# A change to a kernel

A Trainium2 kernel in raw Bass. Each change is traced through the code before it is run; then its result is given, and at the end why.

## The inputs

From the reference program:

~~~python
kernel_name = 'mk_xattn_ffn_d4_seqx_r8_6072d8'
~~~

The reference program's inputs, by name, type and shape:

~~~text
x: float32 [4, 512, 128]
ctx_1024: float32 [4, 32, 128]
mask_B_ik0: int32 [4]
mask_Bx1xSxS2_bk1: bool [4, 1, 512, 32]
L0_xattn_Wq: float32 [128, 512]
L0_xattn_Wk: float32 [128, 512]
L0_xattn_Wv: float32 [128, 512]
L0_xattn_Wo: float32 [512, 128]
L0_xattn_bo: float32 [128]
L0_ffn_gate_w: float32 [8, 128]
L0_ffn_gate_b: float32 [8]
L0_ffn_expert_bias: float32 [8]
L0_ffn_w1: float32 [8, 128, 512]
L0_ffn_b1: float32 [8, 512]
L0_ffn_w2: float32 [8, 512, 128]
L0_ffn_b2: float32 [8, 128]
L1_xattn_Wq: float32 [128, 128]
L1_xattn_Wk: float32 [128, 128]
L1_xattn_Wv: float32 [128, 128]
L1_xattn_Wo: float32 [128, 128]
L1_ffn_gate: float32 [128, 16]
L1_ffn_W1: float32 [16, 128, 256]
L1_ffn_b1: float32 [16, 256]
L1_ffn_W2: float32 [16, 256, 128]
L1_ffn_b2: float32 [16, 128]
L2_xattn_Wq: float32 [128, 128]
L2_xattn_bq: float32 [128]
L2_xattn_Wk: float32 [128, 128]
L2_xattn_bk: float32 [128]
L2_xattn_Wv: float32 [128, 128]
L2_xattn_bv: float32 [128]
L2_xattn_Wo: float32 [128, 128]
L2_xattn_bo: float32 [128]
L2_ffn_fast_b: float32 [16, 16]
L2_ffn_w_fc: float32 [512, 128]
L2_ffn_w_proj: float32 [128, 512]
L2_ffn_u: float32 [512, 16]
L2_ffn_v: float32 [16, 128]
L2_ffn_gate: float32 []
L3_xattn_Wq: float32 [128, 128]
L3_xattn_Wk: float32 [128, 128]
L3_xattn_Wv: float32 [128, 128]
L3_xattn_Wo: float32 [128, 128]
L3_ffn_signatures_raw: float32 [64, 128]
L3_ffn_knot_values: float32 [8]
L3_ffn_temperature: float32 [1]
L3_ffn_compress_w1: float32 [128, 32]
L3_ffn_compress_b1: float32 [32]
L3_ffn_compress_w2: float32 [32, 2]
L3_ffn_compress_b2: float32 [2]
L3_ffn_spline_w1: float32 [64, 2, 16]
L3_ffn_spline_b1: float32 [64, 16]
L3_ffn_spline_w2: float32 [64, 16, 1]
L3_ffn_spline_b2: float32 [64, 1]
L3_ffn_directions: float32 [64, 128]
L3_ffn_norm_gamma: float32 [128]
L3_ffn_norm_beta: float32 [128]
L3_ffn_output_scale: float32 [1]
~~~

## The kernel

This version passes the check below. Parts that the changes do not touch are left out, as marked.

~~~python
from contextlib import ExitStack
import concourse.bass as bass
from concourse import mybir
F32 = mybir.dt.float32
F32R = mybir.dt.float32r
U8 = mybir.dt.uint8
I32 = mybir.dt.int32
ALU = mybir.AluOpType
ACT = mybir.ActivationFunctionType
AX_X = mybir.AxisListType.X
P = 128
B, S, D = 4, 512, 128
W = S // P
SK = 32
H0, DH0, KW = 8, 64, 8
H, DH = 16, 8
HC = 4
VC = HC * DH + HC
EPS = 1e-5
BIG = 3.0e38
MOE = {1: (8, 4), 3: (16, 2)}
TOPK = {1: 1, 3: 3}
NEG3 = -1.0e9 * DH ** 0.5
KNOTS = 8
CL, TPC = 8, 8
NT = CL * TPC
T = B * W
GT = 4
# ... lines 29 to 34 stand in the diff
REGION = T
GRID = 16
TAB = 4 * GRID + 1 + D
COMP = 32
def build(nc, A, out):
    ctx = ExitStack()
    with ctx:
        def sb(name, cols, parts=P, dt=F32):
            return ctx.enter_context(nc.sbuf_tensor(name, [parts, cols], dt))
        def sem(name):
            return ctx.enter_context(nc.semaphore(name))
        def tile_of_(buf, i, n):
            return buf[:, i * n:(i + 1) * n]
        x = sb("x", B * S)
        bank = [ctx.enter_context(nc.psum_tensor(f"bank{i}", [P, 512], F32)) for i in range(8)]
        xT_ps, s_ps, e_ps, o_ps, y_ps = bank[0], bank[2:4], bank[4:6], [bank[6], bank[1]], bank[7]
        ident = sb("ident", P)
        ones = sb("ones", P)
        onerow = sb("onerow", P, parts=1)
        mask16 = sb("mask16", H)
        mask4 = sb("mask4", HC)
        desc = sb("desc", 16)
# ... lines 57 to 67 left out
        b2all = sb("b2all", 16 * P)
        wk0, wv0, wq0T, wo0 = (b2all[:, i * 512:(i + 1) * 512] for i in range(4))
# ... lines 70 to 104 left out
        b1 = {l: sb(f"b1_{l}", MOE[l][0] * MOE[l][1]) for l in MOE}
# ... lines 106 to 132 left out
        at_list = sb("at_list", 64, parts=1, dt=I32)
        es_late = sb("es_late", 72, parts=1, dt=I32)
        zero = sb("zero", GT * P)
        wall = sb("wall", 2 * 4096)
        WHALF = 4096
        w1s = {1: [e_sb[:, 0:512], e_sb[:, 512:1024], eT[:, 0:512], eT[:, 512:1024]], 3: [tile_of_(e_sb, i, 256) for i in range(4)]}
        xsT = on
        hT = r5
        h_sb = sb("h_sb", 2 * 4 * S)
        xs, ys = h_sb[:, 0:BODY * P], h_sb[:, BODY * P:2 * BODY * P]
# ... lines 143 to 243 left out
        s_xs = [sem(f"s_xs{r}") for r in range(2)]
        s_xt = sem("s_xt")
        s_xc = sem("s_xc")
        s_wc = sem("s_wc")
        s_hh = sem("s_hh")
        s_hr = sem("s_hr")
        s_my = sem("s_my")
        s_yb = sem("s_yb")
        s_ys = [sem(f"s_ys{r}") for r in range(2)]
# ... lines 253 to 259 left out
        s_ev = sem("s_ev")
        s_n7 = sem("s_n7")
        s_gm7 = sem("s_gm7")
        s_p7 = sem("s_p7")
        s_out = sem("s_out")
        def tile_of(buf, i, n=P):
            return buf[:, i * n:(i + 1) * n]
        def score_bank(b):
            return bank[2 + b]
        def hidden_bank(b):
            return bank[(1, 6, 7, 0)[b]]
        def one_bank(b):
            return bank[(6, 7, 0, 6)[b]]
        def table_bank(w):
            return bank[(3, 4, 5, 1, 2, 7, 6, 0)[w // 2]]
        def rank_bank(l, b):
            return bank[6] if l == 1 else bank[(0, 3, 4, 5)[b]]
        res_before = {0: 0, 2: 4, 4: 8, 5: 12, 6: 16}
        att_before = {2: 0, 4: 4, 6: 8}
        moe_before = {1: 0, 3: 4}
        tile_before = {1: 0, 3: SLOT_TILES[1]}
        gather_before = {1: 0, 3: 16 * T * TOPK[1]}
# ... lines 282 to 287 stand in the diff
            return bank[7]
        NR = 17 * REGION
        rowbuf = nc.dram_tensor("rowbuf", (NR * P, D), F32, kind="Internal").ap()
        loads = {}
        block = ctx.enter_context(nc.Block())
        @block.sync
        def _(sp):
            def load(s, dst, src):
                sp.dma_start(dst, src).then_inc(s, 16)
                loads[s.name] = loads.get(s.name, 0) + 16
            def rows(src, n=P):
                return src.partition_broadcast(n)
            load(s_c0, ident[:, :], A["ident"])
            load(s_c0, ctxT[:, :], A["ctxT"])
            load(s_c0, peT[:, :], A["peT"])
            load(s_c0, wk0[:, :], A["L0_xattn_Wk"])
            load(s_c0, wv0[:, :], A["L0_xattn_Wv"])
            load(s_c0, wq0T[:, :], A["wq0T"])
            load(s_c1, wo0[:, :], A["wo0"])
            load(s_c1, bo_row[0][:, :], A["bo0"])
            load(s_c1, desc[:, :], A["desc"])
            load(s_c1, tri[:, :], A["tri"])
# ... lines 310 to 326 left out
            load(s_ca, bo4[:, :], rows(A["bo4"]))
# ... lines 328 to 332 left out
            load(s_cm, gb[:, :], rows(A["L0_ffn_gate_b"]))
            load(s_cm, eb[:, :], rows(A["L0_ffn_expert_bias"]))
            load(s_cm, b1[1][:, :], A["b1_1"])
            load(s_cm, b1[3][:, :], A["b1_3"])
            load(s_c5, wfc[:, :].rearrange("p (c f) -> p c f", c=4),
                 A["L2_ffn_w_fc"].rearrange("(c p) f -> p c f", p=P))
            load(s_c5, wpj[:, :], A["L2_ffn_w_proj"])
            load(s_c5, fbT[:, :], A["fbT"])
            load(s_c5, v5[:, :], A["L2_ffn_v"])
            load(s_c5, u5T[:, :], A["uT"])
            load(s_c5, gate5[:, :], rows(A["gate5"]))
            load(s_c7, raw[:, :], A["rawT"])
            load(s_c7, cw1[:, :], A["L3_ffn_compress_w1"])
            load(s_c7, cb1[:, :], A["cb1"])
            load(s_c7, cw2[:, :], A["L3_ffn_compress_w2"])
            load(s_c7, cb2[:, :], rows(A["L3_ffn_compress_b2"]))
            load(s_c7, table[:, :], A["table"])
            load(s_c7, knots[:, :], rows(A["L3_ffn_knot_values"]))
            load(s_c7, temp[:, 0:1], rows(A["L3_ffn_temperature"]))
            load(s_c7, oscale[:, :], rows(A["L3_ffn_output_scale"]))
            load(s_c7, gamma[:, :], rows(A["L3_ffn_norm_gamma"]))
            load(s_c7, beta[:, :], rows(A["L3_ffn_norm_beta"]))
            sp.wait_ge(s_set, 8)
            NZ = 16 * P
            def clear(l, i):
                load(s_zero[l], rowbuf[i * NZ:(i + 1) * NZ].rearrange("(p a r) f -> p a (r f)", p=P, r=GT),
# ... lines 359 to 366 stand in the diff
                sp.dma_start(tile_of(xs, u), rowbuf[bass.ds(at * P, P)]).then_inc(s_xs[u // GT], 16)
            def tile_store(at, u):
                sp.dma_start(rowbuf[bass.ds(at * P, P)], tile_of(ys, u)).then_inc(s_ys[u // GT], 16)
            for l in MOE:
                E, C = MOE[l]
                tb = tile_before[l]
                if l == 1:
                    load(s_wall, wall[:, 0:E * C * P].rearrange("p (e f) -> p e f", e=E), A[f"w1_{l}"].rearrange("e p f -> p e f"))
                    load(s_wall, wall[:, WHALF:WHALF + E * C * P].rearrange("p (e f) -> p e f", e=E), A[f"w2_{l}"].rearrange("e p f -> p e f"))
                    sp.wait_ge(s_pp, 8)
                else:
                    load(s_wall, wall[:, 0:E * C * P].rearrange("p (e f) -> p e f", e=E), A[f"w1_{l}"].rearrange("e p f -> p e f"))
                    load(s_wall, wall[:, WHALF:WHALF + E * C * P].rearrange("p (e f) -> p e f", e=E), A[f"w2_{l}"].rearrange("e p f -> p e f"))
                load(s_b2l, b2all[:, 0:E * P], rows(A["L0_ffn_b2" if l == 1 else "L1_ffn_b2"].rearrange("e f -> (e f)")))
                if l == 1:
                    for i in range(9, 17):
                        clear(3, i)
                sp.wait_ge(s_es, 1 if l == 1 else 2)
                now = tiles_of(0)
# ... lines 386 to 402 stand in the diff
                else:
                    sp.wait_ge(s_o7, b - 1)
                sp.dma_start(out[b].rearrange("(w p) f -> p w f", p=P),
                             tile_of(y7, b, S).rearrange("p (w f) -> p w f", w=W)).then_inc(s_out, 16)
            sp.wait_ge(s_out, 16 * B)
        @block.gpsimd
        def _(pool):
            nc.gpsimd.memset(mhalf[:, :], -0.5).then_inc(s_set, 1)
            nc.gpsimd.memset(onerow[:, :], 1.0).then_inc(s_set, 1)
            nc.gpsimd.memset(ones[:, :], 1.0).then_inc(s_res, 1)
            nc.gpsimd.memset(vZ[:, :], 0.0).then_inc(s_set, 1)
            nc.gpsimd.memset(neg3[:, :], NEG3).then_inc(s_set, 1)
            nc.gpsimd.memset(cap6[:, :], BIG).then_inc(s_set, 1)
            nc.gpsimd.memset(zero[:, :], 0.0).then_inc(s_set, 1)
            nc.gpsimd.memset(gsel[:, :], 0.0).then_inc(s_set, 1)
            nc.gpsimd.memset(es_late[:, :], 0).then_inc(s_set, 1)
            pool.wait_ge(s_set, 8)
            pool.wait_ge(s_res, 1)
            def power(n):
                pool.wait_ge(s_var, n + 1)
                if n:
                    pool.wait_ge(s_xn, n)
# ... lines 425 to 428 left out
            def scatter(l, b, part):
                pool.wait_ge(s_slot, (b + 1) if l == 1 else B + b + 1)
                if b == 0 and part == 0:
                    pool.wait_ge(s_zero[l], loads[s_zero[l].name])
                for w in (2 * part, 2 * part + 1):
                    for k in range(TOPK[l]):
                        t = b * W + w
                        nc.gpsimd.indirect_dma_start(rowbuf[0:MOE[l][0] * REGION * P], bass.IndirectOffsetOnAxis(slots[:, k * T + t:k * T + t + 1], 0), tile_of(xn_all, t), None).then_inc(s_sc_x, 16)
            def gather(l, b, first, last):
                K = TOPK[l]
                if first == 0:
                    for r in range(2):
                        groups = sum(1 for g in range(READY[l][b] // GT) if g % 2 == r)
                        pool.wait_ge(s_ys[r], 16 * GT * (tile_before[l] // BODY + groups))
                for i in range(first, last):
                    c = i % K * T + b * W + i // K
                    nc.gpsimd.indirect_dma_start(tile_of(yg[l][b], i), None, rowbuf[0:MOE[l][0] * REGION * P], bass.IndirectOffsetOnAxis(slots[:, c:c + 1], 0)).then_inc(s_gat[b], 16)
# ... lines 446 to 452 left out
            for part in range(2):
                scatter(1, 0, part)
            power(7)
            for b in range(1, B):
                for part in range(2):
                    scatter(1, b, part)
# ... lines 459 to 470 left out
            for b in range(1, B):
                for part in range(2):
                    scatter(3, b, part)
# ... lines 474 to 533 left out
        def _(dve):
# ... lines 535 to 566 left out
            def keys0():
                dve.wait_ge(s_pp, 1)
                v.tensor_copy(kT0[:, :], bank[6][:, :]).then_inc(s_pv, 1)
            def values0():
# ... lines 571 to 573 left out
                for c in range(4):
                    for r in range(2):
                        i = v.tensor_copy(vz[64 * r:64 * r + 64, c, :, 2 * c + r, :],
                                          bank[1][64 * r:64 * r + 64, c * P:(c + 1) * P].rearrange("p (t j) -> p t j", j=KW))
                i.then_inc(s_pv, 1)
            def queries0():
                a0 = A0[:, :].rearrange("p (t h j) -> p h t j", h=H0, j=KW)
                for g in range(2):
                    dve.wait_ge(s_pp, 3 + g)
                    for h in range(4):
                        i = v.tensor_copy(a0[:, 2 * h + g], bank[2 + g][:, h * P:(h + 1) * P].rearrange("p (t j) -> p t j", j=KW))
                    i.then_inc(s_pv, 1)
            def out0(g):
                dve.wait_ge(s_pp, 5 + g)
                v.tensor_copy(VW0[0:64, g * 512:(g + 1) * 512], bank[4 + g][0:64, :]).then_inc(s_pv, 1)
# ... lines 589 to 602 left out
            def prepare(l, stage):
# ... lines 604 to 618 left out
                elif stage <= B:
# ... lines 620 to 648 left out
            def prepare5(stage):
# ... lines 650 to 652 left out
                elif stage == 1:
                    ternary(wfc, 0, 4)
                elif stage == 2:
                    dve.wait_ge(s_pp, 9)
                    v.tensor_copy(wfcT[:, :], bank[0][:, :])
                    scale_of(wpj, 0, 1)
                elif stage == 3:
                    ternary(wpj, 0, 1)
                elif stage == 4:
                    dve.wait_ge(s_pp, 10)
                    v.tensor_copy(wpjT[:, :], bank[1][:, :]).then_inc(s_pv, 1)
                    dve.wait_ge(s_pp, 11)
                    v.tensor_copy(t1[:, :], bank[0][0:16, 0:P]).then_inc(s_pv, 1)
                else:
                    dve.wait_ge(s_pp, 12)
                    v.scalar_tensor_tensor(wfcT[:, :], bank[1][:, :], gate5[:, 0:1], wfcT[:, :], ALU.mult, ALU.add).then_inc(s_pv, 1)
# ... lines 669 to 730 left out
            def gating(l, b):
                E = MOE[l][0]
# ... lines 733 to 735 left out
                if l == 1:
# ... lines 737 to 739 left out
                    v.tensor_tensor(tiles(gv), tiles(bank[1]), gb[:, :].unsqueeze(1).to_broadcast(w_), ALU.add).then_inc(s_gr, 1)
# ... lines 741 to 763 left out
            def route(l, b):
                E = MOE[l][0]
# ... lines 766 to 783 left out
            def slot_list(l):
                E, NS = MOE[l][0], SLOT_TILES[l]
                G = B * E
                def part(i, n=G):
                    return ab[0:NS, i * 64:i * 64 + n]
                def by_batch(i):
                    return part(i).rearrange("p (b e) -> p b e", b=B)
                rows, tiles, fresh, ends, hot = (part(i) for i in range(5))
                reached, table = ab[0:NS, 320:320 + 2 * G], r5[0:NS, 0:2 * G]
                total = part(7, B)
                wide = xn[0:NS, 0:G * 8]
                index, start, of = (segs[l][0:NS, i * G:(i + 1) * G] for i in range(3))
                v.tensor_tensor(rows.rearrange("p (b e) -> p b e", b=B), seen[0:NS, 0:G].rearrange("p (b e) -> p b e", b=B),
# ... lines 797 to 800 left out
                for h in range(2):
                    v.tensor_tensor(wide.rearrange("p (s m) -> p s m", m=8), rows.unsqueeze(2).to_broadcast([NS, G, 8]),
# ... lines 803 to 839 left out
                v.tensor_copy(es_late[:, 2:NS + 2], list_bank(l)[0:1, 0:NS])
                v.tensor_copy(at_list[:, 0:NS], list_bank(l)[0:1, 64:64 + NS]).then_inc(s_es, 1)
# ... lines 842 to 924 left out
            def period(l, t):
# ... lines 926 to 933 left out
                if l == 6 and t == 1:
                    stats_of(norm_no(6, 3), 3)
                first = 7 if l == 2 else 8
                if t >= first and (t - first) % W == 0 and t < first + T:
                    b = (t - first) // W
                    add_y(l, b)
                    stats_of(norm_no(l + 1, b), b)
            def add_experts(l, b):
                K = TOPK[l]
                dve.drain()
                dve.wait_ge(s_gat[b], landed[l])
                if l == 1:
                    v.tensor_tensor(tile_of(x, b, S), tile_of(x, b, S), yg[1][b], ALU.add)
                else:
                    for k in range(K):
                        add_choice(b, k)
            def add_choice(b, k):
                dve.drain()
                for w in range(W):
                    t = b * W + w
                    v.scalar_tensor_tensor(tile_of(x, t), tile_of(yg[3][b], w * TOPK[3] + k), gk[:, k * T + t:k * T + t + 1],
                                           tile_of(x, t), ALU.mult, ALU.add)
# ... lines 956 to 981 stand in the diff
                if l == 1:
                    dve.wait_ge(s_wall, 32)
                    dve.wait_ge(s_b2l, 16)
                else:
# ... lines 986 to 996 stand in the diff
                return values
            def beside(l, s):
                if l == 1:
                    if s in (3, 5, 9, 12, 16, 19):
                        prepare5((3, 5, 9, 12, 16, 19).index(s))
                    if s in (20, 22):
                        prepare7((s - 20) // 2)
                    if s == 21:
                        add_experts(1, 0)
                        stats_of(norm_no(2, 0), 0)
# ... lines 1007 to 1013 stand in the diff
                            add_choice(b, s - at)
                        if s == at + 3:
                            stats_of(norm_no(4, b), b)
            for stage in range(6):
                prepare(2, stage)
            moe(1)
            add_experts(1, 1)
            stats_of(norm_no(2, 1), 1)
            for t in range(-1, 16):
                period(2, t)
                if t == 11:
                    gating(3, 0)
                if t == 12:
                    route(3, 0)
            period(2, 17)
            gating(3, 1)
            route(3, 1)
            period(2, 19)
            gating(3, 2)
            route(3, 2)
            for stage in range(6):
# ... lines 1035 to 1094 left out
            def sigmoid(buf, count):
                dve.wait_ge(s_ex, count)
# ... lines 1097 to 1165 left out
            v.tensor_tensor(comp7[:, :].rearrange("p (w i) -> p w i", w=T), bank[2][:, 0:2 * T].rearrange("p (w i) -> p w i", w=T),
# ... lines 1167 to 1183 left out
        def _(act):
# ... lines 1185 to 1188 left out
            def copy_xT(n, dst):
                act.wait_ge(s_xT, n + 1)
                a.copy(dst, xT_ps[:, :]).then_inc(s_xnT, 1)
# ... lines 1192 to 1197 left out
            def w_copy(b):
                act.wait_ge(s_pP0, b + 1)
                a.copy(tile_of(pT0, b % 2, 512), e_ps[b % 2][0:64, :]).then_inc(s_pT0, 1)
# ... lines 1201 to 1216 left out
            def normed(l, b):
# ... lines 1218 to 1221 left out
                for w in range(W):
                    i = a.activation(tile_of(dst, w), tile_of(x, b * W + w), ACT.Identity, bias=nmr[:, w:w + 1], scale=rstd[:, w:w + 1])
                i.then_inc(s_xn, 1)
            def turned(l, b):
                n = norm_no(l, b)
                act.wait_ge(s_xT, n + 1)
                if l == 4:
                    a.activation(all_of(b), xT_ps[:, :], ACT.Identity, bias=ones[:, 0:1]).then_inc(s_xnT, 1)
                else:
                    a.copy(all_of(b), xT_ps[:, :]).then_inc(s_xnT, 1)
# ... lines 1232 to 1235 left out
            def copy(l, t):
                act.wait_ge(s_e, att_before[l] * W + t + 1)
                a.copy(tile_of(eT, t % 2, 512), e_ps[t % 2][:, :]).then_inc(s_eT, 1)
            def copy_o(l, b):
                act.wait_ge(s_oP, att_before[l] + b + 1)
                a.copy(oT[:, :], y_ps[:, :]).then_inc(s_oT, 1)
            def copy_logits(b):
                act.wait_ge(s_g, B + b + 1)
                a.copy(lg3[:, b * 64:(b + 1) * 64], xT_ps[:, 0:64]).then_inc(s_lg, 1)
            def period(l, t):
# ... lines 1246 to 1249 left out
                first = 10 if l == 2 else 11
                if t >= first and (t - first) % W == 0 and t < first + T:
                    turned(l + 1, (t - first) // W)
                if l == 2 and t >= 11 and t % W == 3:
                    copy_logits((t - 11) // W)
                if 0 <= t < T:
                    copy(l, t)
                if 0 <= t + 1 < T:
                    exp(l, t + 1)
                first = 5 if l == 2 else 6
                if t >= first and (t - first) % W == 0 and t < first + T:
                    copy_o(l, (t - first) // W)
                if l in TURNED and t in TURNED[l]:
                    normed(l, TURNED[l][t])
                if l == 6 and t == 2:
                    normed(6, 3)
                first = 8 if l == 2 else 9
                if t >= first and (t - first) % W == 0 and t < first + T:
                    normed(l + 1, (t - first) // W)
            def prepare(l, stage):
                i_l = AL.index(l)
                if stage == 0:
                    if l == 2:
                        act.wait_ge(s_ca, loads["s_ca"])
                    act.wait_ge(s_k, i_l + 1)
                    if l == 4:
                        a.activation(kT[:, :], key_bank(l, 0)[:, 0:P], ACT.Identity, bias=bk[:, 0:1]).then_inc(s_kT, 1)
                    else:
                        a.copy(kT[:, :], key_bank(l, 0)[:, 0:P]).then_inc(s_kT, 1)
                else:
                    b = stage - 1
                    act.wait_ge(s_a, 4 * i_l + b + 1)
                    a.copy(aB[l][:, b * 512:(b + 1) * 512], key_bank(l, b % 2)[:, :]).then_inc(s_aB, 1)
# ... lines 1283 to 1322 stand in the diff
            def gate_exp():
                act.wait_ge(s_gsub, 1)
                a.activation(gk[:, :], gk[:, :], ACT.Exp).then_inc(s_gexp, 1)
            act.wait_ge(s_cm, loads["s_cm"])
            for stage in range(5):
                prepare(2, stage)
            moe(1)
            for t in range(-1, 16):
                period(2, t)
            copy_o(2, 3)
            for b in (2, 3):
                normed(3, b)
                turned(3, b)
                copy_logits(b)
                for stage in range(5):
                    prepare(2 * b, stage)
            moe(3)
            def relu5(b):
                for c in range(4):
                    act.wait_ge(s_h5, b * 4 + (c + 1))
                    if b or c >= 2:
                        act.wait_ge(s_q5, b * 4 + (c - 1))
                    a.activation(tile_of(r5, c % 2, S), bank[2 + c][:, :], ACT.Relu).then_inc(s_r5, 1)
# ... lines 1346 to 1362 left out
            def tile_scores(b):
                act.wait_ge(s_sc, b + 1)
                a.copy(tile_of(sc7, b, W * (CL + NT)), score_bank(b)[:, 0:W * (CL + NT)]).then_inc(s_ev, 1)
            def exp7(hf, count):
                act.wait_ge(s_sg, count)
                a.activation(c7[:, hf * T * 4:(hf + 1) * T * 4], c7[:, hf * T * 4:(hf + 1) * T * 4], ACT.Exp).then_inc(s_ex, 1)
            def gelu7(b):
# ... lines 1370 to 1372 left out
                a.activation(tile_of(h7, b % 2, S), hidden_bank(b)[0:COMP, :], ACT.Gelu, bias=cb1[:, 0:1]).then_inc(s_hg7, 1)
            def ones_turned(hf):
                for b in (2 * hf, 2 * hf + 1):
                    act.wait_ge(s_ohP, b + 1)
                    a.copy(tile_of(oneT7, b % 2, S), one_bank(b)[0:NT, :]).then_inc(s_ohT, 1)
            def table_rows(hf):
                for w in range(4 * hf, 4 * hf + 4):
                    act.wait_ge(s_tb, w + 1)
                    a.copy(par7[:, 2 * w * (TAB - D):(2 * w + 2) * (TAB - D)].rearrange("p (w n) -> p w n", w=2),
# ... lines 1382 to 1385 left out
            copy(6, 15)
# ... lines 1387 to 1409 left out
            for b in range(2):
                for w in range(b * W, (b + 1) * W):
                    i = a.activation(tile_of(y7, w), tile_of(y7, w), ACT.Identity, bias=nm7[:, w:w + 1], scale=rs7[:, w:w + 1])
                i.then_inc(s_n7, 1)
        @block.tensor
        def _(pe):
            mm = nc.tensor.matmul
            def transposes(n, src=None):
# ... lines 1418 to 1420 left out
                for w in range(W):
                    i = nc.tensor.transpose(tile_of(xT_ps, w), tile_of(xn if src is None else src, w), ident[:, :])
                i.then_inc(s_xT, 1)
            def bias_then(layer):
                if layer in bo_row:
                    mm(y_ps[:, :], onerow[0:1, :], bo_row[layer][0:1, :], start=True, stop=False, skip_group_check=True)
            def y_matmul(layer, w, lhsT, rhs, first=True, last=True):
                biased = layer in bo_row
                return mm(tile_of(y_ps, w), lhsT, rhs, start=(first and not biased), stop=last, skip_group_check=biased)
            def w_scores(b):
                pe.wait_ge(s_xnT, b + 1)
                for w in range(W):
                    i = mm(s_ps[b % 2][:, w * 64:(w + 1) * 64], tile_of(xnT_all, b * W + w), A0[:, (b * W + w) * 64:(b * W + w + 1) * 64], start=True, stop=True)
                i.then_inc(s_s0, 1)
            def w_turn(b):
                pe.wait_ge(s_p0, b + 1)
                for w in range(W):
                    i = nc.tensor.transpose(e_ps[b % 2][0:64, w * P:(w + 1) * P], p0[:, (b % 2) * 256 + w * 64:(b % 2) * 256 + (w + 1) * 64], ident[:, :])
# ... lines 1439 to 1446 left out
            def logits(l, b):
                E = MOE[l][0]
# ... lines 1449 to 1451 left out
                out_ = bank[1] if l == 1 else xT_ps
                for w in range(W):
                    i = mm(out_[:, w * E:(w + 1) * E], tile_of(xnT_all, b * W + w), gw[l][:, :], start=True, stop=True)
                i.then_inc(s_g, 1)
            def ranks(l, b):
                E = MOE[l][0]
# ... lines 1458 to 1461 left out
                mm(out_[:, 0:(W + 1) * E], tri[:, :], gsel[:, 0:(W + 1) * E], start=True, stop=False, skip_group_check=True)
                for t in range(W):
                    i = mm(out_[:, (t + 1) * E:(W + 1) * E].rearrange("p (n e) -> p n e", e=E), ones[:, :],
                           gsel[:, t * E:(t + 1) * E].unsqueeze(1).to_broadcast([P, W - t, E]), start=False, stop=(t == W - 1), skip_group_check=True)
                i.then_inc(s_rank, 1)
            def slot_list(l):
                NS = SLOT_TILES[l]
                pe.wait_ge(s_tl, 1 if l == 1 else 2)
                for i in range(2):
                    m = mm(list_bank(l)[0:1, i * 64:i * 64 + NS], of_f[0:NS, i:i + 1], ident[0:NS, 0:NS], start=True, stop=True)
                m.then_inc(s_tlP, 1)
            def keys_values0():
                pe.wait_ge(s_hc, 1)
                for c in range(4):
                    i = mm(tile_of(bank[6], c), tile_of(wk0, c), hcT[:, :], start=True, stop=True)
                i.then_inc(s_pp, 1)
                for c in range(4):
                    i = mm(tile_of(bank[1], c), tile_of(wv0, c), hcT[:, :], start=True, stop=True)
                i.then_inc(s_pp, 1)
            def queries0():
                pe.wait_ge(s_pv, 1)
                for g in range(2):
                    r = 64 * g
                    for c in range(4):
                        i = mm(tile_of(bank[2 + g], c), wq0T[r:r + 64, c * P:(c + 1) * P], kT0[r:r + 64, c * P:(c + 1) * P],
                               start=True, stop=True)
                    i.then_inc(s_pp, 1)
            def out0(g):
# ... lines 1490 to 1493 left out
                for t in range(g * W, (g + 1) * W):
                    for c in range(4):
                        i = mm(tile_of(bank[4 + g], t % 4)[0:64], vz[:, c, t, :], tile_of(wo0, c), start=(c == 0), stop=(c == 3))
# ... lines 1497 to 1538 left out
            def turn_x(l, b):
# ... lines 1540 to 1547 left out
                for w in range(W):
                    i = nc.tensor.transpose(tile_of(xT_ps, w), tile_of(src, w), ident[:, :])
                i.then_inc(s_xT, 1)
            def scores(l, t):
# ... lines 1552 to 1556 left out
                elif t >= 2:
                    pe.wait_ge(s_sub, g - 1)
                mm(s_ps[t % 2][:, :], tile_of(xnT_all, t), aB[l][:, (t // W) * 512:(t // W + 1) * 512], start=True, stop=True).then_inc(s_s, 1)
            def e_turn(l, t):
                pe.wait_ge(s_exp, att_before[l] * W + t + 1)
                for c in range(4):
                    i = nc.tensor.transpose(tile_of(e_ps[t % 2], c), e_sb[:, (t % 2) * 512 + c * P:(t % 2) * 512 + (c + 1) * P], ident[:, :])
                i.then_inc(s_e, 1)
            def outputs(l, t):
                p, at = t // 2, (t % 2) * 4 * VC
# ... lines 1567 to 1569 left out
                elif l == 6:
                    pe.wait_ge(s_res, res_before[6] + p)
                for c in range(4):
                    i = mm(o_ps[p % 2][:, at + c * VC:at + (c + 1) * VC],
# ... lines 1574 to 1576 left out
            def o_turn(l, b):
                pe.wait_ge(s_on, att_before[l] * 2 + 2 * b + 2)
                pe.wait_ge(s_res, b + (res_before[l] + 1))
                for w in range(W):
                    i = nc.tensor.transpose(tile_of(y_ps, w), tile_of(on, w), ident[:, :])
                i.then_inc(s_oP, 1)
            def project(l, b):
                pe.wait_ge(s_oT, att_before[l] + b + 1)
                for w in range(W):
                    i = mm(tile_of(y_ps, w), tile_of(oT, w), wo[l][:, :], start=True, stop=True)
                i.then_inc(s_y, 1)
            def period(l, t):
# ... lines 1589 to 1594 left out
                first = 6 if l == 2 else 7
                if t >= first and (t - first) % W == 0 and t < first + T:
                    project(l, (t - first) // W)
# ... lines 1598 to 1605 left out
                first = 9 if l == 2 else 10
                if t >= first and (t - first) % W == 0 and t < first + T:
                    turn_x(l + 1, (t - first) // W)
                if l == 2 and t >= 10 and t % W == 2:
                    logits(3, (t - 10) // W)
            def prepare(l, stage):
                i_l = AL.index(l)
                if stage == 0:
# ... lines 1614 to 1617 left out
                    mm(key_bank(l, 0)[:, 0:P], wk[l][:, :], ctxT[:, :], start=True, stop=True).then_inc(s_k, 1)
                    for b in range(B):
                        i = mm(tile_of(key_bank(l, 1), b), tile_of(ctxR, b), wv[l][:, :], start=True, stop=(l != 4), skip_group_check=(l == 4))
                        if l == 4:
                            i = mm(tile_of(key_bank(l, 1), b), onerow[0:1, :], bv_row[0:1, :], start=False, stop=True, skip_group_check=True)
                    i.then_inc(s_v, 1)
                else:
                    b = stage - 1
                    pe.wait_ge(s_kB, 4 * i_l + b + 1)
                    if b == 1:
                        pe.wait_ge(s_vB, i_l + 1)
                    elif b > 1:
                        pe.wait_ge(s_aB, 4 * i_l + b - 1)
                    mm(key_bank(l, b % 2)[:, :], wq[l][:, :], kB[:, b * 512:(b + 1) * 512], start=True, stop=True).then_inc(s_a, 1)
            def prepare5(stage):
                if stage < 2:
                    if stage == 0:
                        pe.wait_ge(s_c5, loads["s_c5"])
                        pe.wait_ge(s_aB, 4)
                    pe.wait_ge(s_pv, 9 + stage)
                    for c in range(4):
                        i = nc.tensor.transpose(tile_of(bank[stage], c), tile_of(ab, c), ident[:, :])
                    i.then_inc(s_pp, 1)
                    if stage == 1:
                        mm(bank[0][0:16, 0:P], fbT[:, :], v5[:, :], start=True, stop=True).then_inc(s_pp, 1)
                else:
                    pe.wait_ge(s_pv, 12)
                    mm(bank[1][:, :], t1[:, :], u5T[:, :], start=True, stop=True).then_inc(s_pp, 1)
            def moe(l):
# ... lines 1647 to 1700 stand in the diff
                prepare(2, stage)
            moe(1)
            pe.wait_ge(s_aB, 4)
            for t in range(-2, 13):
                period(2, t)
            ranks(3, 0)
            for t in range(13, 17):
                period(2, t)
            o_turn(2, 3)
            ranks(3, 1)
            project(2, 3)
            turn_x(3, 2)
            logits(3, 2)
            ranks(3, 2)
            for stage in range(5):
                prepare(4, stage)
            turn_x(3, 3)
            logits(3, 3)
            ranks(3, 3)
            slot_list(3)
            for stage in range(5):
                prepare(6, stage)
            moe(3)
            def hidden5(b):
                pe.wait_ge(s_xnT, norm_no(5, b) + 1)
                for c in range(4):
                    if b:
                        pe.wait_ge(s_r5, b * 4 + (c - 3))
                    mm(bank[2 + c][:, :], tile_of(wfcT, c), tile_of(xnT_all, b, S), start=True, stop=True).then_inc(s_h5, 1)
            def second5(b):
# ... lines 1731 to 1735 left out
                for w in range(W):
                    for c in range(4):
                        k = (b % 2) * 4 + c
                        i = mm(tile_of(o_ps[b % 2], w), h_sb[:, k * S + w * P:k * S + (w + 1) * P], tile_of(wpjT, c), start=(c == 0), stop=(c == 3))
# ... lines 1740 to 1759 left out
            def scores7(b):
                n = CL + NT
                pe.wait_ge(s_xnT, norm_no(7, b) + 1)
                for w in range(W):
                    i = mm(score_bank(b)[:, w * n:(w + 1) * n], tile_of(xnT_all, b * W + w), rhs7[:, :], start=True, stop=True)
                i.then_inc(s_sc, 1)
            def compress7(b):
                mm(hidden_bank(b)[0:COMP, :], cw1[:, :], tile_of(xnT_all, b, S), start=True, stop=True).then_inc(s_hc7, 1)
            def compressed7(b):
                pe.wait_ge(s_hg7, b + 1)
                for w in range(W):
                    t = b * W + w
                    i = mm(bank[2][:, 2 * t:2 * t + 2], h7[:, (b % 2) * S + w * P:(b % 2) * S + (w + 1) * P], cw2[:, :], start=True, stop=True)
                i.then_inc(s_cp7, 1)
            def turn_ones(b):
                pe.wait_ge(s_oh, b + 1)
                for w in range(W):
                    t = b * W + w
                    i = nc.tensor.transpose(one_bank(b)[0:NT, w * P:(w + 1) * P], one7[:, t * NT:(t + 1) * NT], ident[:, :])
                i.then_inc(s_ohP, 1)
            def table_of(b):
                pe.wait_ge(s_ohT, b + 1)
                for w in range(W):
                    t = b * W + w
                    i = mm(table_bank(t)[:, (t % 2) * TAB:(t % 2 + 1) * TAB], oneT7[:, (b % 2) * S + w * P:(b % 2) * S + (w + 1) * P], table[:, :], start=True, stop=True)
# ... lines 1785 to 1816 left out
def constants(np):
    f = np.float32
    rows = np.arange(P)
# ... lines 1820 to 1830 left out
    return {
        "tri": (rows[:, None] <= rows[None, :]).astype(f),
# ... lines 1833 to 1838 left out
        "ident": np.eye(P, dtype=f),
        "peT": np.ascontiguousarray(pe.T),
        "mask16": (rows[:, None] // DH == np.arange(H)[None, :]).astype(f),
        "mask4": (rows[:, None] // SK == np.arange(HC)[None, :]).astype(f),
# ... lines 1843 to 1846 left out
def kernel(**inputs):
# ... lines 1848 to 1850 left out
    I = {k: np.asarray(v) for k, v in inputs.items()}
# ... lines 1852 to 1875 left out
    for l, name in ((1, "L0_ffn_"), (3, "L1_ffn_")):
        E, C = MOE[l]
        u = "w" if l == 1 else "W"
        A[f"b1_{l}"] = lay(I[name + "b1"].reshape(E, C, P).transpose(2, 0, 1).reshape(P, E * C))
        A[f"w1_{l}"] = lay(I[name + u + "1"])
        A[f"w2_{l}"] = lay(I[name + u + "2"].reshape(E, C, P, D).transpose(0, 2, 1, 3).reshape(E, P, C * D))
# ... lines 1882 to 1895 left out
~~~

## The check

Each version is built for the chip and then run in the instruction-level simulator with its race detector on. The run must end, and the outputs must be finite and agree with the reference within bounds. A version can fail by a data race, a semaphore race, a deadlock, NaN or inf, wrong values, a read of memory that it has not written, or a refusal by the build. The simulator fills memory that was never written with NaN and refuses most reads of bytes that still belong to an earlier tile.

## Change 1, to the kernel above

~~~diff
--- before.py
+++ after.py
@@ -29,6 +29,8 @@
 BODY = 2 * GT
 SLOT_TILES = {l: -(-(T * TOPK[l] + MOE[l][0] - 1) // BODY) * BODY for l in MOE}
 RING = 4
+LAG = {1: (2, 3), 3: (2, 4)}
+DEEP = {1: 2, 3: 4}
 ADDED = {2: {3: 2, 6: 3}, 4: {2: 2, 7: 3}}
 TURNED = {2: {0: 1, 4: 2, 7: 3}, 4: {0: 1, 3: 2, 8: 3}}
 READY = {l: [-(-(((b + 1) * W * P * TOPK[l] + MOE[l][0] * (P - 1)) // P) // GT) * GT for b in range(B)] for l in MOE}
@@ -282,6 +284,16 @@
         landed = {1: 16 * W * TOPK[1], 3: 16 * W * (TOPK[1] + TOPK[3])}
         def norm_no(l, b):
             return 4 * l + b
+        def turn_bank(s):
+            return bank[4 + s % 2][:, s // 2 % 2 * P:(s // 2 % 2 + 1) * P]
+        def mid_bank(l, s, c):
+            at = s // 2 % (DEEP[l] // 2) * 256 + c * P
+            return bank[2 + s % 2][:, at:at + P]
+        def mid_rows(l, s, c):
+            at = s % DEEP[l] * (1024 // DEEP[l]) + c * P
+            return hT[:, at:at + P]
+        def second_bank(s):
+            return bank[6 + s % 2][:, s // 2 % 2 * P:(s // 2 % 2 + 1) * P]
         def key_bank(l, i):
             return bank[(2, 6)[i]] if l == 4 else bank[i]
         def list_bank(l):
@@ -359,8 +371,8 @@
                      zero[:, :].unsqueeze(1).to_broadcast([P, NZ // (P * GT), GT * P]))
             for i in range(9):
                 clear(1, i)
-            def tiles_of(i):
-                _, values = nc.values_load_multi_w_load_instructions(at_list[0:1, bass.ds(i * BODY, BODY)], engines=(mybir.EngineType.SP,), min_val=0, max_val=NR - 1,
+            def tiles_of(first):
+                _, values = nc.values_load_multi_w_load_instructions(at_list[0:1, bass.ds(first, BODY)], engines=(mybir.EngineType.SP,), min_val=0, max_val=NR - 1,
                                                                      skip_runtime_bounds_check_because="minimums on the chip bound them")
                 return values
             def tile_load(at, u):
@@ -386,17 +398,24 @@
                 sp.wait_ge(s_sc_x, gather_before[l] + 16 * T * TOPK[l])
                 for u in range(BODY):
                     tile_load(now[u], u)
-                for i in range(1, SLOT_TILES[l] // BODY):
-                    after = tiles_of(i)
+                lag = LAG[l][1]
+                for i in range(SLOT_TILES[l] // BODY - 1):
+                    after = tiles_of((i + 1) * BODY)
+                    if i:
+                        now = tiles_of(i * BODY - lag)
                     for u in range(BODY):
-                        sp.wait_ge(s_xt, tb + (i - 1) * BODY + u + 1)
+                        s = i * BODY + u
+                        sp.wait_ge(s_xt, tb + s + 1)
                         tile_load(after[u], u)
-                        sp.wait_ge(s_yb, tb + (i - 1) * BODY + u + 1)
-                        tile_store(now[u], u)
-                    now = after
-                for u in range(BODY):
-                    sp.wait_ge(s_yb, tb + SLOT_TILES[l] - BODY + u + 1)
-                    tile_store(now[u], u)
+                        if s >= lag:
+                            sp.wait_ge(s_yb, tb + s - lag + 1)
+                            tile_store(now[u] if i else now[u - lag], (s - lag) % BODY)
+                first = SLOT_TILES[l] - BODY - lag
+                for part, count in ((tiles_of(first), lag), (tiles_of(first + lag), BODY)):
+                    for k in range(count):
+                        sp.wait_ge(s_yb, tb + first + 1)
+                        tile_store(part[k], first % BODY)
+                        first += 1
             for b in (0, 2, 1, 3):
                 if b < 2:
                     sp.wait_ge(s_p7, b + 1)
@@ -956,26 +975,24 @@
             def moe(l):
                 E, C = MOE[l]
                 tb, n = tile_before[l], MOE[l][1] * P
-                def add_bias(s, u, e):
+                N, lag = SLOT_TILES[l], LAG[l][1]
+                def add_bias(s, e):
+                    if s % GT == 0 and s >= BODY:
+                        dve.wait_ge(s_ys[s % BODY // GT], 16 * GT * ((tb + s) // BODY))
                     dve.wait_ge(s_my, s + (tb + 1))
-                    v.tensor_tensor(tile_of(ys, u), bank[6 + u % 2][:, 0:P], b2all[:, bass.ds(e * P, P)], ALU.add).then_inc(s_yb, 1)
+                    v.tensor_tensor(tile_of(ys, s % BODY), second_bank(s), b2all[:, bass.ds(e * P, P)], ALU.add).then_inc(s_yb, 1)
                 def weight(s, e):
                     if s >= RING:
                         dve.wait_ge(s_hh, s + (tb + 1 - RING))
                     v.tensor_copy(w1s[l][s % RING], wall[:, bass.ds(e * n, n)]).then_inc(s_wc, 1)
                 def body(i):
-                    experts = v_loads(es_late[0:1, bass.ds(i * BODY, BODY + 4)], E)
-                    if i == 0:
-                        weight(0, experts[2])
-                        weight(1, experts[3])
+                    at = max(0, i * BODY + 2 - lag)
+                    experts = v_loads(es_late[0:1, bass.ds(at, i * BODY + BODY + 2 - at)], E)
                     for u in range(BODY):
                         s = i * BODY + u
-                        if s + 2 < SLOT_TILES[l]:
-                            weight(s + 2, experts[u + 4])
-                        if s >= 2:
-                            if (u - 2) % GT == 0 and s >= BODY + 2:
-                                dve.wait_ge(s_ys[(u - 2) % BODY // GT], 16 * GT * (tb // BODY + (s - 2) // BODY))
-                            add_bias(s - 2, (u - 2) % BODY, experts[u])
+                        weight(s, experts[s + 2 - at])
+                        if s >= lag:
+                            add_bias(s - lag, experts[s - lag + 2 - at])
                         if u % 2:
                             dve.drain()
                         beside(l, s)
@@ -986,11 +1003,11 @@
                     dve.wait_ge(s_wall, 64)
                     dve.wait_ge(s_b2l, 32)
                 dve.wait_ge(s_es, 1 if l == 1 else 2)
-                for i in range(SLOT_TILES[l] // BODY):
+                for i in range(N // BODY):
                     body(i)
-                experts = v_loads(es_late[0:1, bass.ds(SLOT_TILES[l], 2)], E)
-                for u in range(2):
-                    add_bias(SLOT_TILES[l] - 2 + u, BODY - 2 + u, experts[u])
+                experts = v_loads(es_late[0:1, bass.ds(N + 2 - lag, lag)], E)
+                for k in range(lag):
+                    add_bias(N - lag + k, experts[k])
             def v_loads(src, E):
                 _, values = nc.values_load_multi_w_load_instructions(src, engines=(mybir.EngineType.DVE,), min_val=0, max_val=E - 1,
                                                                         skip_runtime_bounds_check_because="a minimum on the chip bounds them")
@@ -1007,7 +1024,7 @@
                 else:
                     if s in (4, 12):
                         gate_weights((s - 4) // 8)
-                    for b, at in enumerate((47, 59)):
+                    for b, at in enumerate((49, 60)):
                         if s == at:
                             dve.wait_ge(s_gat[b], landed[3])
                         if at <= s < at + 3:
@@ -1283,40 +1300,46 @@
             def moe(l):
                 E, C = MOE[l]
                 tb = tile_before[l]
-                def rows(s, u, early):
+                lag = LAG[l][0]
+                def rows(s):
                     act.wait_ge(s_xt, s + (tb + 1))
-                    if not early or tb:
-                        act.wait_ge(s_hh, s + (tb - 1))
-                    a.copy(tile_of(xsT, u % 2), bank[4 + u % 2][:, 0:P]).then_inc(s_xc, 1)
-                def relu(s, u, e):
+                    if s >= 4:
+                        act.wait_ge(s_hh, s + (tb - 3))
+                    elif tb:
+                        act.wait_ge(s_hh, tb)
+                    a.copy(tile_of(xsT, s % 4), turn_bank(s)).then_inc(s_xc, 1)
+                def relu(s, e):
                     act.wait_ge(s_hh, s + (tb + 1))
-                    if s >= 2 or tb:
-                        act.wait_ge(s_my, s + (tb - 1))
+                    if s >= DEEP[l]:
+                        act.wait_ge(s_my, s + (tb + 1 - DEEP[l]))
+                    elif tb:
+                        act.wait_ge(s_my, tb)
                     for c in range(C):
-                        i = a.activation(hT[:, (u % 2) * 512 + c * P:(u % 2) * 512 + (c + 1) * P], bank[2 + u % 2][:, c * P:(c + 1) * P],
-                                         ACT.Relu, bias=b1[l][:, bass.ds(e * C + c, 1)])
+                        i = a.activation(mid_rows(l, s, c), mid_bank(l, s, c), ACT.Relu, bias=b1[l][:, bass.ds(e * C + c, 1)])
                     i.then_inc(s_hr, 1)
                 def experts_of(at, count):
                     _, values = nc.values_load_multi_w_load_instructions(es_late[0:1, bass.ds(at, count)], engines=(mybir.EngineType.Activation,), min_val=0, max_val=E - 1,
                                                                          skip_runtime_bounds_check_because="a minimum on the chip bounds them")
                     return values
                 def body(i):
-                    experts = experts_of(i * BODY + 1, BODY)
+                    experts = experts_of(i * BODY + 2 - lag, BODY)
                     for u in range(BODY):
                         s = i * BODY + u
-                        rows(s, u, s < 2)
-                        if s >= 1:
-                            relu(s - 1, (u - 1) % BODY, experts[u])
+                        rows(s)
+                        if s >= lag:
+                            relu(s - lag, experts[u])
                         if l == 3 and s == 6:
                             gate_exp()
-                        if l == 3 and s == 55:
+                        if l == 3 and s == 56:
                             normed(4, 0)
-                        if l == 3 and s == 59:
+                        if l == 3 and s == 60:
                             turned(4, 0)
                 act.wait_ge(s_es, 1 if l == 1 else 2)
                 for i in range(SLOT_TILES[l] // BODY):
                     body(i)
-                relu(SLOT_TILES[l] - 1, BODY - 1, experts_of(SLOT_TILES[l] + 1, 1)[0])
+                experts = experts_of(SLOT_TILES[l] + 2 - lag, lag)
+                for k in range(lag):
+                    relu(SLOT_TILES[l] - lag + k, experts[k])
                 if l == 1:
                     normed(2, 0)
                     turned(2, 0)
@@ -1647,54 +1670,63 @@
                 E, C = MOE[l]
                 tb = tile_before[l]
                 n = C * P
-                def turn(i, s, u, early):
-                    if u % GT == 0:
-                        pe.wait_ge(s_xs[u // GT], 16 * GT * (i + tb // BODY + 1))
-                    if not early or tb:
-                        pe.wait_ge(s_xc, s + (tb - 1))
-                    nc.tensor.transpose(bank[4 + u % 2][:, 0:P], tile_of(xs, u), ident[:, :]).then_inc(s_xt, 1)
-                def hidden(s, u, early):
+                hidden_lag, second_lag = LAG[l]
+                def turn(s):
+                    if s % GT == 0:
+                        pe.wait_ge(s_xs[s % BODY // GT], 16 * GT * ((s + tb) // BODY + 1))
+                    if s >= 4:
+                        pe.wait_ge(s_xc, s + (tb - 3))
+                    elif tb:
+                        pe.wait_ge(s_xc, tb)
+                    nc.tensor.transpose(turn_bank(s), tile_of(xs, s % BODY), ident[:, :]).then_inc(s_xt, 1)
+                def hidden(s):
                     pe.wait_ge(s_wc, s + (tb + 1))
                     pe.wait_ge(s_xc, s + (tb + 1))
-                    if not early or tb:
-                        pe.wait_ge(s_hr, s + (tb - 1))
+                    if s >= DEEP[l]:
+                        pe.wait_ge(s_hr, s + (tb + 1 - DEEP[l]))
+                    elif tb:
+                        pe.wait_ge(s_hr, tb)
                     for c in range(C):
-                        h = mm(tile_of(bank[2 + u % 2], c), tile_of(w1s[l][s % RING], c), tile_of(xsT, u % 2), start=True, stop=True)
+                        h = mm(mid_bank(l, s, c), tile_of(w1s[l][s % RING], c), tile_of(xsT, s % 4), start=True, stop=True)
                     h.then_inc(s_hh, 1)
                 def experts_of(at, count):
                     _, values = nc.values_load_multi_w_load_instructions(es_late[0:1, bass.ds(at, count)], engines=(mybir.EngineType.PE,), min_val=0, max_val=E - 1,
                                                                          skip_runtime_bounds_check_because="a minimum on the chip bounds them")
                     return values
-                def second(s, u, early, e):
+                def second(s, e):
                     pe.wait_ge(s_hr, s + (tb + 1))
-                    if not early or tb:
-                        pe.wait_ge(s_yb, s + (tb - 1))
+                    if s >= 4:
+                        pe.wait_ge(s_yb, s + (tb - 3))
+                    elif tb:
+                        pe.wait_ge(s_yb, tb)
                     for c in range(C):
-                        y = mm(bank[6 + u % 2][:, 0:P], hT[:, (u % 2) * 512 + c * P:(u % 2) * 512 + (c + 1) * P],
+                        y = mm(second_bank(s), mid_rows(l, s, c),
                                wall[:, bass.ds(e * n + (WHALF + c * P), P)], start=(c == 0), stop=(c == C - 1))
                     y.then_inc(s_my, 1)
                 def body(i):
-                    experts = experts_of(i * BODY, BODY)
+                    at = max(0, i * BODY + 2 - second_lag)
+                    experts = experts_of(at, i * BODY + BODY + 2 - second_lag - at)
                     for u in range(BODY):
                         s = i * BODY + u
-                        turn(i, s, u, s < 2)
-                        if s >= 1:
-                            hidden(s - 1, (u - 1) % BODY, s < 3)
-                        if s >= 2:
-                            second(s - 2, (u - 2) % BODY, s < 4, experts[u])
+                        turn(s)
+                        if s >= hidden_lag:
+                            hidden(s - hidden_lag)
+                        if s >= second_lag:
+                            second(s - second_lag, experts[s - second_lag + 2 - at])
                         if l == 1 and s in (7, 14, 18):
                             prepare5((7, 14, 18).index(s))
-                        if l == 3 and s == 57:
+                        if l == 3 and s == 58:
                             turn_x(4, 0)
-                last = SLOT_TILES[l] - 1
+                N = SLOT_TILES[l]
                 pe.wait_ge(s_es, 1 if l == 1 else 2)
                 pe.wait_ge(s_wall, 32 if l == 1 else 64)
                 for i in range(SLOT_TILES[l] // BODY):
                     body(i)
-                hidden(last, BODY - 1, False)
-                experts = experts_of(SLOT_TILES[l], 2)
-                second(last - 1, BODY - 2, False, experts[0])
-                second(last, BODY - 1, False, experts[1])
+                experts = experts_of(N + 2 - second_lag, second_lag)
+                for s in range(N, N + second_lag):
+                    if s - hidden_lag < N:
+                        hidden(s - hidden_lag)
+                    second(s - second_lag, experts[s - N])
                 if l == 1:
                     turn_x(2, 0)
             for stage in range(5):
~~~

### Trace

1. Hunks in order.
- Constants: `LAG`, `DEEP` are new. With T=16, SLOT_TILES is 24 (l=1) and 64 (l=3); BODY=8.
- Bank helpers: `turn_bank` (banks 4,5, two 128-column halves), `mid_bank` (banks 2,3; two 256-column halves for l=3), `mid_rows` (hT=r5), `second_bank` (banks 6,7, halves).
- SP: `tiles_of(first)`, loads and stores staggered by lag 3/4; s_xt, s_yb, s_xs, s_ys.
- DVE moe: `add_bias`, `weight`, `body`, tail; es_late windows, s_my, s_wc, s_hh.
- DVE beside: add_choice starts move to 49 and 60.
- ACT moe: rows, relu, tail; xsT four slots; normed/turned at 56/60.
- PE moe: turn, hidden, second, tail; turn_x(4,0) at 58.

2. SP indices. For l=1, lag 3, i=0: s=3 stores `now[u - lag]`=now[0] into slot 0. At i=1, `now = tiles_of(i * BODY - lag)` starts at tile 5, and u=0 stores tile 5 from slot 5. The loop ends at s=15, so the last store there is tile 12. The tail begins at first=24-8-3=13: three tiles, 13 to 15, then eight, 16 to 23. For l=3 the loop ends at s=55 with store 51, and the tail is 52 to 55, then 56 to 63. The reads end at at_list[64], its exact length. The indices close.

3. es_late windows. DVE i=0: at=0, ten values, and weight(s) uses index s+2, 2 to 9. i=1, l=3: at=6, twelve values; weight index reaches 7+4=11 and add index is u. PE l=1: i=0 loads 7, and second(s-3) uses s-1, 2 to 6; i=1 starts at 7 and uses u; the tail starts at 23. ACT: window i*8, so relu(s-2) uses entry s. The tails end at 26 or 66, within 72 columns. These close on the two-entry offset of `es_late[:, 2:NS + 2]`.

4. SBUF reuse. rows(s) writes xsT slot s%4 after `s_hh, s + (tb - 3)`, meaning hidden(s-4) is done. `tile_of(on, w)` in o_turn shows that on has four tiles. mid_rows for l=3 uses 4×256 columns of r5, the same 1024 that l=1 used before. relu(s) waits s_my for second(s-DEEP). weight(s) keeps the RING guard of 4. ys slot reuse: add_bias(8) waits s_ys[0]≥64, the stores of tiles 0 to 3; add_bias(12) waits s_ys[1]≥64. All close at byte level.

5. Is there a deadlock? PE step s: turn(s), hidden(s-2), second(s-lag). Take l=1, s=10. hidden(8) needs weight(8), which follows add_bias(4) on DVE, and second(4) ran at PE step 7. It also needs relu(6) (`s_hr`≥7), at ACT step 8 after turn(8). second(7) needs relu(7), at ACT step 9, which needs second(5), PE step 8. add_bias(8) at DVE step 11 needs the store of tile 3, SP s=6, which needs only turn(6) and add_bias(3). The tail at s=24..26 issues hidden(22), hidden(23), second(21..23). prepare5: DVE stages at 3 and 5 precede PE's at 7; DVE 16 needs PE 14; PE 18 needs DVE 16; DVE 19 needs PE 18. No cycle appears in the printed waits.

6. Layer 3 side work. READY[3] gives 28 tiles for b=0 and 40 for b=1, all storable well before DVE steps 49 and 60. add_choice(1) takes 60, 61, 62 and stats 63, still inside 64. stats(4,0) at 52, normed at 56, turn_x at 58 and turned at 60 keep their order. The waits inside the unprinted helpers cannot be checked here.

7. PSUM bytes. turn(s) and turn(s-4) share a half; `s_xc, s + (tb - 3)` means rows(s-4) is done. hidden(s) waits relu(s-DEEP), and second(s) waits add_bias(s-4). The bytes are guarded. Accumulation is safe too: `start=(c == 0)` clears the bank's bits, but each group finishes on the PE before the next begins, so no open group loses its bits.

8. PSUM banks: are the two halves of one bank kept apart between engines? Take l=1, s=4. turn(4) writes bank 4, columns 0:128, after s_xc≥1, rows(0). rows(2) reads bank 4, columns 128:256. What has the PE waited for before turn(4)? At step 3, hidden(1) waited `s_xc`≥2, which is rows(1). second(0) waited relu(0), s_hr≥1; on ACT relu(0) is issued in step 2 after rows(2). ACT is a strict FIFO per the Trainium skill, so rows(2) precedes relu(0) there. Hence at turn(4) in l=1, second(0) transitively orders rows(2). In general for l=1, second(s-4) at step s-1 waits relu(s-4), issued after rows(s-2). That pair closes by ACT queue order.

9. The same pair with l=3, lag 4: at step s-1 second(s-5) waits relu(s-5), issued at ACT step s-3 after rows(s-3). hidden(s-3) waits rows(s-3). Nothing reaches rows(s-2). With s=10: turn(10) writes bank 4, columns 128:256, needing s_xc≥tb+7; rows(8) reads bank 4, columns 0:128, and is first covered by s_xc≥tb+9, waited by hidden(8) after turn(10). These are unordered.

10. The others. second(s) for l=1: second(6) writes bank 6, columns 128:256, needing s_yb≥3; add_bias(4) reads bank 6, columns 0:128, completing at s_yb=5. PE's earlier waits: hidden(7) at the same step needs weight(7), which on DVE precedes add_bias(4). relu(6) needs second(4) only. So second(6) may write while DVE reads bank 6, already in layer 1. In l=3, hidden(s) waits relu(s-4), while relu(s-2) may still read the other 256 columns of its bank. Before the change `s_yb, s + (tb - 1)` covered the preceding user of each bank.

11. Does a different column range excuse this? The Trainium skill's PSUM page says that a PE write and an engine read in one bank and quadrant collide even at disjoint columns, and it asks for guarding by bank. All these accesses cover all 128 partitions. What remains uncertain is whether the detector works by bank or by byte.

12. Weighing. Indices, byte guards and progress hold. The fault is the shared bank: second(6) against add_bias(4) is met first, in layer 1, and the l=3 pairs follow. The forecast is a PSUM bank conflict reported as a data race. If the detector looked only at bytes, a pass would be expected, with the riskiest access, second(s)'s half, closed by `pe.wait_ge(s_yb, s + (tb - 3))`.

Verdict before the run: it fails with a data race (chance of passing: 42 in 100).

### Result

The version failed with a data race.

~~~text
PsumBankConflict: PSUM bank conflict (core 0): Activation READ(bank4) and the earlier PE WRITE(bank4) both use PSUM bank 4, partitions 0-31, and nothing orders them: the earlier instruction is PE instruction #214 and engine Activation is only synchronized with PE instructions through #212.
Prior Instruction I-9143 :  PE Matmult out=[dt.float32@bank4_set+128:[[512, 128], [1, 128]]] in=[dt.float32@ident_set:[[128, 128], [1, 128]], dt.float32@h_sb_set+256:[[4096, 128], [1, 128]]] start_tensor_calc=True stop_tensor_calc=True is_transpose=True tile_size=(128, 128) tile_position=(0, 0)  update:S[s_xt]++1
Current Instruction I-6118 : ACT TensorCopy wait:S[s_xt]>=1 out=[dt.float32@on_set:[[512, 128], [1, 128]]] in=[dt.float32@bank4_set:[[512, 128], [1, 128]]]  update:S[s_xc]++1
~~~

## Trying a fix

Activation's read of bank 4 waits `s_xt`>=1, so it is rows(0), columns 0:128. PE instruction #214 writes at +128: turn(2) of layer 1. Activation is synchronized with PE only through #212. Since turn(2) meets neither branch of `if s >= 4` / `elif tb`, it runs without waiting for rows(0). Step 8 closed this kind of pair through second(s-4), which does not exist at s=2. The change set it off by stretching the `s_xc` guard from two tiles to four while `turn_bank` still alternates two banks. The `s_yb` guard, and layer 3's `s_hr` guard, slip alike (steps 10 and 11). A repair can have each PE write await the bank's previous reader, two tiles back. Waiting in PE keeps the new lags and SBUF rings; a bank per tile would need more banks.

~~~diff
--- before.py
+++ after.py
@@ -1675,6 +1675,6 @@
                     if s % GT == 0:
                         pe.wait_ge(s_xs[s % BODY // GT], 16 * GT * ((s + tb) // BODY + 1))
-                    if s >= 4:
-                        pe.wait_ge(s_xc, s + (tb - 3))
+                    if s >= 2:
+                        pe.wait_ge(s_xc, s + (tb - 1))
                     elif tb:
                         pe.wait_ge(s_xc, tb)
@@ -1683,6 +1683,6 @@
                     pe.wait_ge(s_wc, s + (tb + 1))
                     pe.wait_ge(s_xc, s + (tb + 1))
-                    if s >= DEEP[l]:
-                        pe.wait_ge(s_hr, s + (tb + 1 - DEEP[l]))
+                    if s >= 2:
+                        pe.wait_ge(s_hr, s + (tb - 1))
                     elif tb:
                         pe.wait_ge(s_hr, tb)
@@ -1696,6 +1696,6 @@
                 def second(s, e):
                     pe.wait_ge(s_hr, s + (tb + 1))
-                    if s >= 4:
-                        pe.wait_ge(s_yb, s + (tb - 3))
+                    if s >= 2:
+                        pe.wait_ge(s_yb, s + (tb - 1))
                     elif tb:
                         pe.wait_ge(s_yb, tb)
~~~

Each PE write now follows the last read of its bank. The new risk is a deadlock, but at PE step s the three waits ask for rows(s-2), relu(s-4) and add_bias(s-lag-2), all issued by ACT or DVE at step s-2, whose needs lie at earlier PE steps. The tails close likewise: second(23) needs add_bias(21), the first in DVE's tail. A second fault in unprinted helpers, hidden by this early stop, is the remaining doubt; a pass is expected. Chance of passing: 86 in 100.

The patched version passed the check.

The run confirms the three waits together; none was tried alone, and the patched version was not run on a chip. Only the bank 4 pair was reported; the pairs behind the `s_yb` and `s_hr` waits are read from the code. The patch cures the fault: a bank's reader finishes before PE writes there again. It gives up the overlap between the column ranges of a bank, but keeps `LAG` and the deeper SBUF slots. By the code, the second column range that `turn_bank` and `second_bank`, and `mid_bank` in layer 3, give a bank now serves nothing and could be dropped. For layer 1 the `s_hr` count is unchanged.

## Why change 1 failed

The rule comes from the PSUM page of the Trainium skill: two engines on one bank and quadrant need an order, even at disjoint columns. The starting kernel had it from waits two tiles back, such as `pe.wait_ge(s_xc, s + (tb - 1))`. On a chip overlapping accesses raise `PSUM_COLLISION` and colliding reads return wrong data, so harm is possible there; the failing version was not run on one.

The trace in hindsight. The forecast was right, and so was the kind of cause; steps 9 to 11 decided it, but the reported pair was missed.

Step 2, "into slot 0": `tile_store` reads ys slot 0 and writes `rowbuf`; the indices stand.

Step 8, "In general for l=1, second(s-4) at step s-1": no such call exists at s=2 and 3, so turn(3) against rows(1) was open too.

Step 10, "relu(6) needs second(4) only": it also waits `s_hh` for hidden(6); the conclusion stands. Its last sentence holds for banks 6 and 7 only; the `s_xc` and `s_hr` waits of the same count covered the others.

Step 12, "second(6) against add_bias(4) is met first": the turn(2) pair is, and second(2) against add_bias(0) is already unordered.

The result settles step 11's doubt: for two engines in PSUM the detector works by bank and quadrant, not by byte. In the patched version the pairs of steps 9 and 10 are ordered by the two-tile waits. Steps 5 and 6 partly rest on left-out helpers.

To carry over. When a change splits a PSUM bank into column ranges and loosens the waits to match, check order per bank and quadrant between one engine's accesses and another engine's accesses to the other range, the first trips, where the wait is skipped, included.
